# A change to a kernel

A Trainium2 kernel in raw Bass. Each change is traced through the code before it is run; then its result is given, and at the end why.

## The inputs

From the reference program:

~~~python
kernel_name = 'mk_gnn_ffn_d1_gnn_r8_50ce30'
~~~

The reference program's inputs, by name, type and shape:

~~~text
x: float32 [6250, 256]
src: int32 [200000]
dst: int32 [200000]
edge_weight: float32 [200000]
edge_weight_n2: float32 [200000]
L0_gnn_gamma: float32 [256]
L0_gnn_beta: float32 [256]
L0_gnn_W_in: float32 [256, 256]
L0_gnn_b_in: float32 [256]
L0_gnn_W_out: float32 [256, 256]
L0_gnn_b_out: float32 [256]
L0_gnn_W_x2i: float32 [512, 512]
L0_gnn_b_x2i: float32 [512]
L0_gnn_W_h2h: float32 [256, 512]
L0_ffn_attention_mask: float32 [8, 1, 1, 512]
L0_ffn_wr: float32 [256, 1]
L0_ffn_br: float32 [1]
L0_ffn_w1: float32 [256, 1024]
L0_ffn_b1: float32 [1024]
L0_ffn_w2: float32 [1024, 256]
L0_ffn_b2: float32 [256]
~~~

## The kernel

This version passes the check below.

~~~python
import numpy as np
import concourse.bass as bass
from concourse import mybir
from contextlib import ExitStack
P = 128
EPS = 1e-5
def gnn_ffn(nc, x, src, dst, iw, ow, gamma, beta, w_in, b_in, w_out, b_out, w_x2i, b_x2i, w_h2h,
            wr, br, w1, b1, w2, b2, out):
    f32, bf16, i32 = mybir.dt.float32, mybir.dt.bfloat16, mybir.dt.int32
    ALU, ACT, AX = mybir.AluOpType, mybir.ActivationFunctionType, mybir.AxisListType
    NODES, D = x.shape
    EDGES = src.shape[0]
    H = w1.shape[1]
    NB = -(-NODES // P)
    LAST = NODES - (NB - 1) * P
    NPAD = NB * P
    TILES = -(-EDGES // P)
    FULL = EDGES // P
    TAIL = EDGES - FULL * P
    G = 4
    GROUPS = -(-(TILES + NB - 1) // G)
    GROUPS += GROUPS % 2
    EC = -(-(GROUPS * G + G) // P)
    NT = EC * P
    CF, REST = FULL // P, FULL % P
    assert EC == CF + 1 and TILES < NT
    TOPK = max(1, NODES // 2) - 1
    XC = 7
    NX = NB // XC
    assert NX * XC == NB and D == 2 * P
    HC = H // P
    records = nc.dram_tensor("edge_records", [NT, 4 * P], f32, kind="Internal").ap()
    feat_in_table = nc.dram_tensor("feat_in_table", [NPAD, D], f32, kind="Internal").ap()
    a_out_tables = [nc.dram_tensor(f"a_out_table{k}", [NPAD + P, D], f32, kind="Internal").ap() for k in range(G)]
    block_list = nc.dram_tensor("pair_blocks", [NT], i32, kind="Internal").ap()
    with ExitStack() as ctx:
        def sem(name):
            return ctx.enter_context(nc.semaphore(name))
        node_h = ctx.enter_context(nc.sbuf_tensor("node_h", [P, NB, D], f32))
        node_f = ctx.enter_context(nc.sbuf_tensor("node_f", [P, NB, D], f32))
        node_a = ctx.enter_context(nc.sbuf_tensor("node_a", [P, NB, D], f32))
        WORK = 15400
        work = ctx.enter_context(nc.sbuf_tensor("work", [P, WORK], f32))
        banks = [ctx.enter_context(nc.psum_tensor(f"bank{i}", [P, 512], f32)) for i in range(8)]
        class Cut:
            def __init__(self, tensor, words, at=0):
                self.tensor, self.words, self.at = tensor, words, at
            def take(self, n):
                a = self.tensor[:, self.at:self.at + n]
                self.at += n
                assert self.at <= self.words, self.at
                return a
        fixed = Cut(work, WORK)
        ident = fixed.take(P)
        ones = fixed.take(P)
        lower = fixed.take(P)
        number = fixed.take(NT // P)
        spare_row = fixed.take(1)
        col_b = fixed.take(P // 2).bitcast(bf16)
        flags = fixed.take(4)
        WORDS_FIXED = fixed.at
        cut = Cut(work, WORK, WORDS_FIXED)
        pair_src = cut.take(NT)
        pair_iw = cut.take(NT)
        pair_ow = cut.take(NT)
        pair_dloc = cut.take(NT // 2).bitcast(bf16)
        pair_block = cut.take(NT).bitcast(i32)
        ring_at = cut.at
        hot = [cut.take(G * P).rearrange("p (u n) -> p u n", u=G) for _ in range(2)]
        hot_iw = [cut.take(G * P).rearrange("p (u n) -> p u n", u=G) for _ in range(2)]
        same_ow = [cut.take(G * P).rearrange("p (u n) -> p u n", u=G) for _ in range(2)]
        eq = cut.take(G * P).rearrange("p (u n) -> p u n", u=G)
        mix = cut.take(G * P).rearrange("p (u n) -> p u n", u=G)
        rows = [cut.take(D) for _ in range(G)]
        out_rows = [cut.take(G * D) for _ in range(2)]
        gather_idx = [cut.take(G).bitcast(i32) for _ in range(2)]
        scatter_idx = [cut.take(G).bitcast(i32) for _ in range(2)]
        earlier = [cut.take(G) for _ in range(2)]
        spare = cut.take(G)
        pre = Cut(work, WORK, ring_at)
        w_io = pre.take(2 * 2 * D).rearrange("p (k n) -> p k n", k=2)
        b_io = pre.take(2 * D)
        gamma_b = pre.take(D)
        beta_b = pre.take(D)
        mean_b = pre.take(D)
        scale_b = pre.take(D)
        tmp_b = pre.take(D)
        sq = [pre.take(D) for _ in range(2)]
        hT = [pre.take(D).rearrange("p (k n) -> p k n", k=2) for _ in range(2)]
        fi_stage = [pre.take(D) for _ in range(2)]
        assert pre.at <= WORK
        stats = node_a[:, 0:2, :].rearrange("p a b -> p (a b)")[:, 0:NB * 6].rearrange("p (t s) -> p t s", t=NB)
        mv = node_a[:, 2, 0:NB * 2].rearrange("p (t s) -> p t s", t=NB)
        rstd = node_a[:, 3, 0:NB]
        edge = Cut(node_f[:, :, :].rearrange("p t d -> p (t d)"), NB * D)
        src_i = edge.take(NT).bitcast(i32).rearrange("p (c e) -> p c e", e=P)
        dst_i = edge.take(NT).bitcast(i32).rearrange("p (c e) -> p c e", e=P)
        iw_f = edge.take(NT).rearrange("p (c e) -> p c e", e=P)
        ow_f = edge.take(NT).rearrange("p (c e) -> p c e", e=P)
        keys = edge.take(NT)
        diag = edge.take(NT).rearrange("p (c e) -> p c e", e=P)
        junk = edge.take(NT)
        key_i = edge.take(EC).bitcast(i32)
        key_f = edge.take(EC)
        tile_f = edge.take(EC)
        tile_i = edge.take(EC).bitcast(i32)
        blk_f = edge.take(EC)
        blk_i = edge.take(EC).bitcast(i32)
        blk_off = edge.take(EC)
        edge2 = Cut(node_a[:, :, :].rearrange("p t d -> p (t d)"), NB * D, 4 * D)
        rec = edge2.take(EC * 4 * P).rearrange("p (c e f) -> p c e f", c=EC, f=4)
        const_ready = sem("const_ready")
        const_dep = sem("const_dep")
        pads_ready = sem("pads_ready")
        edges_in = sem("edges_in")
        x_in = sem("x_in")
        x_pad = sem("x_pad")
        params_in = sem("params_in")
        rec_int = sem("rec_int")
        rec_flt = sem("rec_flt")
        rec_saved = sem("rec_saved")
        diag_ready = sem("diag_ready")
        keys_row = sem("keys_row")
        dve = sem("dve")
        tiles_known = sem("tiles_known")
        blocks_known = sem("blocks_known")
        block_saved = sem("block_saved")
        block_row = sem("block_row")
        rec_back = sem("rec_back")
        dloc_ready = sem("dloc_ready")
        recT = sem("recT")
        rec_done = sem("rec_done")
        node_a_free = sem("node_a_free")
        node_a_zero = sem("node_a_zero")
        tables_zero = sem("tables_zero")
        var_ready = sem("var_ready")
        std_ready = sem("std_ready")
        xhat_ready = sem("xhat_ready")
        colsum = sem("colsum")
        centered = sem("centered")
        sq_ready = sem("sq_ready")
        sq_used = sem("sq_used")
        cvar_ready = sem("cvar_ready")
        cstd_ready = sem("cstd_ready")
        h_ready = sem("h_ready")
        hT_psum = sem("hT_psum")
        hT_ready = sem("hT_ready")
        feat_psum = sem("feat_psum")
        feat_ready = sem("feat_ready")
        fi_saved = [sem(f"fi_saved{i}") for i in range(2)]
        diag_done = sem("diag_done")
        bcast_done = sem("bcast_done")
        sel_done = sem("sel_done")
        sel_own = sem("sel_own")
        gidx_ready = sem("gidx_ready")
        sidx_ready = sem("sidx_ready")
        idx_own = sem("idx_own")
        issued = sem("issued")
        post_own = sem("post_own")
        mix_psum = sem("mix_psum")
        mix_ready = sem("mix_ready")
        out_psum = sem("out_psum")
        out_ready = sem("out_ready")
        in_psum = sem("in_psum")
        in_added = sem("in_added")
        gathered = [sem(f"gathered{u}") for u in range(G)]
        scattered = [sem(f"scattered{u}") for u in range(G)]
        post = Cut(work, WORK, WORDS_FIXED)
        wx = post.take(4 * 2 * D).rearrange("p (k n) -> p k n", k=4)
        wh = post.take(2 * 2 * D).rearrange("p (k n) -> p k n", k=2)
        w1_s = post.take(2 * H).rearrange("p (k n) -> p k n", k=2)
        w2_s = post.take(HC * D).rearrange("p (k n) -> p k n", k=HC)
        bx_b = post.take(2 * D)
        b2_b = post.take(D)
        wr_b = post.take(D)
        br_b = post.take(1)
        b1_c = post.take(HC)
        w_all = post.take(NB)
        small = post.take(NB * 8).rearrange("p (k t) -> p k t", k=8)
        minus_half = post.take(1)
        st6 = [post.take(6) for _ in range(2)]
        mv2 = [post.take(2) for _ in range(2)]
        rs2 = [post.take(1) for _ in range(2)]
        upper = post.take(P)
        u32s = post.take(8).bitcast(i32)
        cnts = post.take(2)
        acc_t = post.take(G * D).rearrange("p (k d) -> p k d", k=G)
        x_t = post.take(D)
        ao = post.take(D)
        aT = post.take(6 * P).rearrange("p (k n) -> p k n", k=6)
        gates = post.take(2 * D)
        th = post.take(2 * D)
        x1 = post.take(D)
        xn = post.take(D)
        assert post.at <= WORK, post.at
        ffn = Cut(node_h[:, :, :].rearrange("p t d -> p (t d)"), NB * D)
        hid = [ffn.take(HC * 512).rearrange("p (k n) -> p k n", k=HC) for _ in range(2)]
        y_t = [ffn.take(D) for _ in range(2)]
        o_t = [ffn.take(D) for _ in range(2)]
        main_done = sem("main_done")
        post_w = sem("post_w")
        acc_in_s = sem("acc_in_s")
        acc_used = sem("acc_used")
        xr_in = sem("xr_in")
        pool_sum = sem("pool_sum")
        ao_ready = sem("ao_ready")
        trans6 = sem("trans6")
        aT_ready = sem("aT_ready")
        gate_psum = sem("gate_psum")
        gate_in = sem("gate_in")
        gate_out = sem("gate_out")
        var2 = sem("var2")
        rs2_ready = sem("rs2_ready")
        xn_ready = sem("xn_ready")
        xnT_psum = sem("xnT_psum")
        xnT_ready = sem("xnT_ready")
        pconst = sem("pconst")
        pconst_dep = sem("pconst_dep")
        w_done = sem("w_done")
        w_padded = sem("w_padded")
        cnt_ready = sem("cnt_ready")
        tot_ready = sem("tot_ready")
        hid_psum = sem("hid_psum")
        hid_ready = sem("hid_ready")
        y_psum = sem("y_psum")
        y_taken = sem("y_taken")
        o_ready = sem("o_ready")
        o_saved = [sem(f"o_saved{i}") for i in range(2)]
        THRESH_ROUNDS = 32
        FG = -(-NB // 4)
        nblk = [min(4, NB - 4 * g) for g in range(FG)]
        block = ctx.enter_context(nc.Block())
        @block.sync
        def _(sp):
            sp.wait_ge(pads_ready, 4)
            for a, s in ((src, src_i), (dst, dst_i), (iw, iw_f), (ow, ow_f)):
                sp.dma_start(s[:, 0:CF, :], a[0:CF * P * P].rearrange("(c q e) -> q c e", q=P, e=P)).then_inc(edges_in, 16)
                sp.dma_start(s[0:REST, CF, :], a[CF * P * P:FULL * P].rearrange("(q e) -> q e", e=P)).then_inc(edges_in, 16)
                sp.dma_start(s[REST:REST + 1, CF, 0:TAIL], a[FULL * P:EDGES].rearrange("(q e) -> q e", q=1)).then_inc(edges_in, 16)
            sp.wait_ge(x_pad, 1)
            whole = x[0:(NB - 1) * P, :].rearrange("(t p) d -> p t d", p=P)
            for c in range(NX):
                n = min(XC, NB - 1 - c * XC)
                sp.dma_start(node_h[:, c * XC:c * XC + n, :], whole[:, c * XC:c * XC + n, :]).then_inc(x_in, 16)
            sp.dma_start(node_h[0:LAST, NB - 1, :], x[(NB - 1) * P:NODES, :]).then_inc(x_in, 16)
            sp.wait_ge(rec_int, 2)
            sp.wait_ge(rec_flt, 2)
            sp.dma_start(records.rearrange("(c q) f -> q c f", q=P), rec.rearrange("p c e f -> p c (e f)")).then_inc(rec_saved, 16)
            sp.wait_ge(blocks_known, 1)
            with nc.allow_non_contiguous_dma(reason="one word per pair"):
                sp.dma_start(block_list.rearrange("(c q) -> q c", q=P), blk_i).then_inc(block_saved, 16)
            sp.wait_ge(block_saved, 16)
            sp.dma_start(pair_block[0:1, :], block_list.rearrange("(a n) -> a n", a=1)).then_inc(block_row, 16)
            sp.wait_ge(node_a_zero, 1)
            for t in a_out_tables:
                sp.dma_start(t[0:NPAD, :].rearrange("(t p) d -> p t d", p=P), node_a[:, :, :]).then_inc(tables_zero, 16)
                sp.dma_start(t[NPAD:NPAD + P, :], node_a[:, 0, :]).then_inc(tables_zero, 16)
            for t in range(NB):
                sp.wait_ge(feat_ready, t + 1)
                sp.dma_start(feat_in_table[t * P:(t + 1) * P, :], fi_stage[t % 2]).then_inc(fi_saved[t % 2], 16)
            sp.wait_ge(main_done, 3)
            sp.dma_start(wx, w_x2i.rearrange("(k p) n -> p k n", p=P)).then_inc(post_w, 16)
            sp.dma_start(wh, w_h2h.rearrange("(k p) n -> p k n", p=P)).then_inc(post_w, 16)
            sp.dma_start(w1_s, w1.rearrange("(k p) n -> p k n", p=P)).then_inc(post_w, 16)
            sp.dma_start(w2_s, w2.rearrange("(k p) n -> p k n", p=P)).then_inc(post_w, 16)
            sp.dma_start(bx_b, b_x2i.partition_broadcast(P)).then_inc(post_w, 16)
            sp.dma_start(b2_b, b2.partition_broadcast(P)).then_inc(post_w, 16)
            sp.dma_start(wr_b, wr.rearrange("d o -> (o d)").partition_broadcast(P)).then_inc(post_w, 16)
            sp.dma_start(br_b, br.partition_broadcast(P)).then_inc(post_w, 16)
            with nc.allow_non_contiguous_dma(reason="b1 by hidden unit"):
                sp.dma_start(b1_c, b1.rearrange("(k p) -> p k", p=P)).then_inc(post_w, 16)
            for t in range(NB):
                n = P if t < NB - 1 else LAST
                if t:
                    sp.wait_ge(acc_used, 2 * t)
                for k in range(G):
                    sp.dma_start(acc_t[:, k, :], a_out_tables[k][t * P:(t + 1) * P, :]).then_inc(acc_in_s, 16)
                sp.dma_start(x_t[0:n, :], x[t * P:t * P + n, :]).then_inc(xr_in, 16)
            for t in range(NB):
                n = P if t < NB - 1 else LAST
                sp.wait_ge(o_ready, t + 1)
                sp.dma_start(out[t * P:t * P + n, :], o_t[t % 2][0:n, :]).then_inc(o_saved[t % 2], 16)
            sp.wait_ge(o_saved[0], 16 * ((NB + 1) // 2))
            sp.wait_ge(o_saved[1], 16 * (NB // 2))
        @block.gpsimd
        def _(pool):
            pool.memset(src_i[:, CF, :], 0).then_inc(pads_ready, 1)
            pool.memset(dst_i[:, CF, :], NPAD - 1).then_inc(pads_ready, 1)
            pool.memset(iw_f[:, CF, :], 0.0).then_inc(pads_ready, 1)
            pool.memset(ow_f[:, CF, :], 0.0).then_inc(pads_ready, 1)
            pool.memset(node_h[:, NB - 1, :], 0.0).then_inc(x_pad, 1)
            pool.memset(ident, 0.0).then_inc(const_dep, 1)
            pool.memset(lower, 1.0).then_inc(const_dep, 1)
            pool.memset(ones, 1.0).then_inc(const_ready, 1)
            pool.iota(number, pattern=[[P, EC]], base=0, channel_multiplier=1,
                      allow_small_or_imprecise_dtypes=True).then_inc(const_ready, 1)
            pool.iota(spare_row, pattern=[[0, 1]], base=NPAD, channel_multiplier=1,
                      allow_small_or_imprecise_dtypes=True).then_inc(const_ready, 1)
            pool.iota(col_b, pattern=[[1, P]], base=0, channel_multiplier=0,
                      allow_small_or_imprecise_dtypes=True).then_inc(const_ready, 1)
            pool.wait_ge(const_dep, 2)
            pool.affine_select(out=ident, in_=ident, pattern=[[-1, P]], compare_op=ALU.not_equal, fill=1.0,
                               base=0, channel_multiplier=1).then_inc(const_ready, 1)
            pool.affine_select(out=lower, in_=lower, pattern=[[-1, P]], compare_op=ALU.is_gt, fill=0.0,
                               base=0, channel_multiplier=1).then_inc(const_ready, 1)
            pool.wait_ge(tiles_known, 1)
            pool.wait_ge(rec_saved, 16)
            for c in range(EC):
                pool.indirect_dma_start(rec[:, c, :, :].rearrange("p e f -> p (e f)"), None, records,
                                        bass.IndirectOffsetOnAxis(tile_i[:, c:c + 1], 0)).then_inc(rec_back, 16)
            pool.wait_ge(node_a_free, 1)
            pool.memset(node_a[:, :, :], 0.0).then_inc(node_a_zero, 1)
            pool.wait_ge(tables_zero, 32 * G)
            pool.wait_ge(fi_saved[0], 16 * ((NB + 1) // 2))
            pool.wait_ge(fi_saved[1], 16 * (NB // 2))
            def gather(g, h, u, first):
                pool.wait_ge(gidx_ready, g + 1)
                if not first:
                    pool.wait_ge(in_psum, G * (g - 1) + u + 1)
                pool.sem_inc(issued, 1)
                pool.indirect_dma_start(rows[u], None, feat_in_table,
                                        bass.IndirectOffsetOnAxis(gather_idx[h][:, u:u + 1], 0)).then_inc(gathered[u], 16)
            def scatter(g, h, u, first):
                pool.wait_ge(sidx_ready, g + 1)
                pool.wait_ge(out_ready, G * g + u + 1)
                if not first:
                    pool.wait_ge(scattered[u], 16 * g)
                pool.sem_inc(issued, 1)
                pool.indirect_dma_start(a_out_tables[u], bass.IndirectOffsetOnAxis(scatter_idx[h][:, u:u + 1], 0),
                                        out_rows[h][:, u * D:(u + 1) * D], None, compute_op=ALU.add).then_inc(scattered[u], 16)
            def turn_of(g, h, first):
                for u in range(G):
                    gather(g, h, u, False)
                    scatter(g - 1, 1 - h, u, first)
            for u in range(G):
                gather(0, 0, u, True)
            turn_of(1, 1, True)
            with pool.Fori(1, GROUPS // 2) as turn:
                for h in range(2):
                    turn_of(turn * 2 + h, h, False)
            for u in range(G):
                scatter(GROUPS - 1, 1, u, False)
            for u in range(G):
                pool.wait_ge(scattered[u], 16 * GROUPS)
            pool.memset(flags[:, 2:3], 0.0).then_inc(main_done, 1)
            pool.wait_ge(main_done, 3)
            pool.memset(upper, 1.0).then_inc(pconst_dep, 1)
            pool.memset(minus_half, -0.5).then_inc(pconst_dep, 1)
            pool.wait_ge(pconst_dep, 2)
            pool.affine_select(out=upper, in_=upper, pattern=[[1, P]], compare_op=ALU.is_gt, fill=0.0,
                               base=0, channel_multiplier=-1).then_inc(pconst, 1)
            for t in range(NB):
                pool.wait_ge(acc_in_s, 16 * G * (t + 1))
                pool.tensor_tensor(out=acc_t[:, 0, :], in0=acc_t[:, 0, :], in1=acc_t[:, 1, :], op=ALU.add).then_inc(pool_sum, 1)
                pool.tensor_tensor(out=acc_t[:, 2, :], in0=acc_t[:, 2, :], in1=acc_t[:, 3, :], op=ALU.add).then_inc(pool_sum, 1)
                pool.wait_ge(var2, t + 1)
                pool.tensor_tensor(out=rs2[t % 2], in0=mv2[t % 2][:, 1:2], in1=minus_half, op=ALU.pow).then_inc(rs2_ready, 1)
            pool.wait_ge(w_done, 1)
            pool.affine_select(out=w_all, in_=w_all, pattern=[[-P, NB]], compare_op=ALU.is_ge, fill=-3.0e38,
                               base=NODES - 1, channel_multiplier=-1).then_inc(w_padded, 1)
        @block.scalar
        def _(act):
            with nc.allow_non_contiguous_dma(reason="parameters"):
                act.dma_start(w_io[:, :, 0:D], w_in.rearrange("(k p) n -> p k n", p=P)).then_inc(params_in, 16)
                act.dma_start(w_io[:, :, D:2 * D], w_out.rearrange("(k p) n -> p k n", p=P)).then_inc(params_in, 16)
                act.dma_start(b_io[:, 0:D], b_in.partition_broadcast(P)).then_inc(params_in, 16)
                act.dma_start(b_io[:, D:2 * D], b_out.partition_broadcast(P)).then_inc(params_in, 16)
                act.dma_start(gamma_b, gamma.partition_broadcast(P)).then_inc(params_in, 16)
                act.dma_start(beta_b, beta.partition_broadcast(P)).then_inc(params_in, 16)
            act.wait_ge(edges_in, 16 * 12)
            nc.scalar.activation(rec[:, :, :, 2], iw_f, ACT.Copy).then_inc(rec_flt, 1)
            nc.scalar.activation(rec[:, :, :, 3], ow_f, ACT.Copy).then_inc(rec_flt, 1)
            for c in range(EC):
                act.wait_ge(recT, c + 1)
                b = banks[4 + c % 4]
                s = slice(c * P, (c + 1) * P)
                nc.scalar.activation(pair_src[:, s], b[:, 0:P], ACT.Copy)
                nc.scalar.activation(pair_dloc[:, s], b[:, P:2 * P], ACT.Copy)
                nc.scalar.activation(pair_iw[:, s], b[:, 2 * P:3 * P], ACT.Copy)
                nc.scalar.activation(pair_ow[:, s], b[:, 3 * P:4 * P], ACT.Copy).then_inc(rec_done, 1)
            act.wait_ge(var_ready, 1)
            nc.scalar.activation(rstd, rstd, ACT.Sqrt).then_inc(std_ready, 1)
            for t in range(NB):
                act.wait_ge(centered, t // XC + 1)
                if t >= 2:
                    act.wait_ge(sq_used, t - 1)
                nc.scalar.activation(sq[t % 2], node_h[:, t, :], ACT.Square).then_inc(sq_ready, 1)
            act.wait_ge(cvar_ready, 1)
            nc.scalar.activation(tmp_b, tmp_b, ACT.Sqrt).then_inc(cstd_ready, 1)
            for t in range(NB):
                act.wait_ge(hT_psum, t + 1)
                if t >= 2:
                    act.wait_ge(feat_psum, t - 1)
                nc.scalar.activation(hT[t % 2], banks[t % 2][:, 0:D].rearrange("p (k n) -> p k n", k=2),
                                     ACT.Copy).then_inc(hT_ready, 1)
            def group(g, h, first):
                act.wait_ge(mix_psum, g + 1)
                if not first:
                    act.wait_ge(out_psum, G * g)
                nc.scalar.activation(mix, banks[1][:, :].rearrange("p (u n) -> p u n", u=G), ACT.Copy).then_inc(mix_ready, 1)
                for u in range(0, G, 2):
                    act.wait_ge(out_psum, G * g + u + 2)
                    if first is False:
                        act.wait_ge(scattered[u], 16 * (g - 1))
                        act.wait_ge(scattered[u + 1], 16 * (g - 1))
                    nc.scalar.activation(out_rows[h][:, u * D:(u + 2) * D], banks[2 + u // 2][:, :],
                                         ACT.Copy).then_inc(out_ready, 2)
            group(0, 0, True)
            group(1, 1, None)
            with act.Fori(1, GROUPS // 2) as turn:
                for h in range(2):
                    group(turn * 2 + h, h, False)
            for t in range(NB):
                act.wait_ge(trans6, t + 1)
                if t:
                    act.wait_ge(gate_psum, t)
                nc.scalar.activation(aT[:, 0:4, :], banks[0][:, :].rearrange("p (k n) -> p k n", k=4), ACT.Copy)
                nc.scalar.activation(aT[:, 4:6, :], banks[1][:, 0:2 * P].rearrange("p (k n) -> p k n", k=2),
                                     ACT.Copy).then_inc(aT_ready, 1)
                act.wait_ge(gate_in, t + 1)
                nc.scalar.activation(th[:, 0:D], gates[:, 0:D], ACT.Tanh, scale=0.5)
                nc.scalar.activation(th[:, D:2 * D], gates[:, D:2 * D], ACT.Tanh).then_inc(gate_out, 1)
                act.wait_ge(xnT_psum, t + 1)
                nc.scalar.activation(node_a[:, t, :], banks[3][:, 0:D], ACT.Copy).then_inc(xnT_ready, 1)
            k = 0
            for g in range(FG):
                n = nblk[g] * P
                for c in range(HC):
                    act.wait_ge(hid_psum, k + 1)
                    if g >= 2 and c == 0:
                        act.wait_ge(y_psum, 4 * (g - 1))
                    nc.scalar.activation(hid[g % 2][:, c, 0:n], banks[4 + k % 2][:, 0:n], ACT.Gelu_apprx_tanh,
                                         bias=b1_c[:, c:c + 1]).then_inc(hid_ready, 1)
                    k += 1
        @block.vector
        def _(v):
            chain = [0]
            def own(ins):
                chain[0] += 1
                ins.then_inc(dve, 1)
                v.wait_ge(dve, chain[0])
            v.wait_ge(edges_in, 16 * 12)
            nc.vector.tensor_copy(rec[:, :, :, 0], src_i).then_inc(rec_int, 1)
            nc.vector.tensor_copy(rec[:, :, :, 1], dst_i).then_inc(rec_int, 1)
            own(nc.vector.tensor_scalar(key_i, dst_i[:, :, 0], 7, None, ALU.logical_shift_right))
            v.wait_ge(const_ready, 6)
            own(nc.vector.tensor_tensor(key_f, key_i, number, ALU.add))
            own(nc.vector.memset(key_f[0:1, 0:1], 0.0))
            nc.vector.tensor_tensor(diag, ident.unsqueeze(1).to_broadcast([P, EC, P]),
                                    key_f.unsqueeze(2).to_broadcast([P, EC, P]), ALU.mult).then_inc(diag_ready, 1)
            v.wait_ge(keys_row, 1)
            for b in range(4):
                n = min(512, NT - 512 * b)
                ins = nc.vector.tensor_copy(keys[:, 512 * b:512 * b + n], banks[b][:, 0:n])
            own(ins)
            for c in range(EC):
                own(nc.vector.tensor_scalar(junk, keys, number[:, c:c + 1], 0.0, ALU.is_le, ALU.add,
                                            accum_out=tile_f[:, c:c + 1]))
            own(nc.vector.tensor_scalar(tile_f, tile_f, -1.0, None, ALU.add))
            nc.vector.tensor_copy(tile_i, tile_f).then_inc(tiles_known, 1)
            own(nc.vector.tensor_tensor(blk_f, number, tile_f, ALU.subtract))
            nc.vector.tensor_copy(blk_i, blk_f).then_inc(blocks_known, 1)
            own(nc.vector.tensor_scalar(blk_off, blk_f, float(P), None, ALU.mult))
            v.wait_ge(rec_back, 16 * EC)
            nc.vector.tensor_tensor(rec[:, :, :, 1], rec[:, :, :, 1], blk_off.unsqueeze(2).to_broadcast([P, EC, P]),
                                    ALU.subtract).then_inc(dloc_ready, 1)
            v.wait_ge(x_in, 16 * (NX + 1))
            for t in range(NB):
                ins = nc.vector.bn_stats(stats[:, t, :], node_h[:, t, :])
            own(ins)
            for t in range(NB):
                ins = nc.vector.bn_aggr(mv[:, t, :], stats[:, t, :])
            own(ins)
            nc.vector.tensor_scalar(rstd, mv[:, :, 1], EPS, None, ALU.add).then_inc(var_ready, 1)
            v.wait_ge(std_ready, 1)
            own(nc.vector.reciprocal(rstd, rstd))
            for t in range(NB):
                nc.vector.tensor_scalar(node_h[:, t, :], node_h[:, t, :], mv[:, t, 0:1], rstd[:, t:t + 1],
                                        ALU.subtract, ALU.mult).then_inc(xhat_ready, 1)
            v.wait_ge(params_in, 16 * 6)
            v.wait_ge(colsum, 1)
            own(nc.vector.tensor_scalar(mean_b, banks[0][:, 0:D], 1.0 / NODES, None, ALU.mult))
            v.wait_ge(xhat_ready, NB)
            for c in range(NX):
                s = node_h[:, c * XC:(c + 1) * XC, :]
                nc.vector.tensor_tensor(s, s, mean_b.unsqueeze(1).to_broadcast([P, XC, D]),
                                        ALU.subtract).then_inc(centered, 1)
            v.wait_ge(colsum, 2)
            nc.vector.tensor_scalar(tmp_b, banks[1][:, 0:D], 1.0 / NODES, EPS, ALU.mult, ALU.add).then_inc(cvar_ready, 1)
            v.wait_ge(cstd_ready, 1)
            own(nc.vector.reciprocal(scale_b, tmp_b))
            own(nc.vector.tensor_tensor(scale_b, scale_b, gamma_b, ALU.mult))
            v.wait_ge(sq_ready, NB)
            for c in range(NX):
                s = node_h[:, c * XC:(c + 1) * XC, :]
                own(nc.vector.tensor_tensor(s, s, scale_b.unsqueeze(1).to_broadcast([P, XC, D]), ALU.mult))
                nc.vector.tensor_tensor(s, s, beta_b.unsqueeze(1).to_broadcast([P, XC, D]),
                                        ALU.add).then_inc(h_ready, 1)
            v.wait_ge(rec_done, EC)
            nc.vector.memset(flags[:, 0:1], 0.0).then_inc(node_a_free, 1)
            for t in range(NB):
                v.wait_ge(feat_psum, t + 1)
                b = banks[2 + t % 2]
                if t >= 2:
                    v.wait_ge(fi_saved[t % 2], 16 * (t // 2))
                nc.vector.tensor_tensor(node_f[:, t, :], b[:, D:2 * D], b_io[:, D:2 * D], ALU.add)
                nc.vector.tensor_tensor(fi_stage[t % 2], b[:, 0:D], b_io[:, 0:D], ALU.add).then_inc(feat_ready, 1)
            v.wait_ge(fi_saved[0], 16 * ((NB + 1) // 2))
            v.wait_ge(fi_saved[1], 16 * (NB // 2))
            v.wait_ge(node_a_zero, 1)
            def cols(a, g):
                return a[:, bass.ds(g * G, G)]
            def wide(a):
                return a.unsqueeze(2).to_broadcast([P, G, P])
            def rows4(a):
                return a.unsqueeze(1).to_broadcast([P, G, P])
            def spread(g, first):
                if not first:
                    v.wait_ge(sel_own, 4 * g)
                nc.vector.tensor_tensor(eq, rows4(ident), wide(cols(pair_src, g)), ALU.mult).then_inc(diag_done, 1)
            def select(g, h, first):
                if not first:
                    v.wait_ge(in_psum, G * (g - 1))
                nc.vector.tensor_scalar(gather_idx[h], cols(pair_src, g), 0.0, None, ALU.add).then_inc(gidx_ready, 1)
                nc.vector.tensor_tensor(hot[h], rows4(col_b), wide(cols(pair_dloc, g)), ALU.is_equal).then_inc(sel_own, 1)
                v.wait_ge(bcast_done, g + 1)
                nc.vector.tensor_tensor(eq, banks[0][:, :].rearrange("p (u n) -> p u n", u=G), wide(cols(pair_src, g)),
                                        ALU.is_equal).then_inc(sel_own, 1)
                v.wait_ge(sel_own, 4 * g + 2)
                nc.vector.tensor_tensor(hot_iw[h], hot[h], wide(cols(pair_iw, g)), ALU.mult)
                nc.vector.tensor_tensor(same_ow[h], eq, wide(cols(pair_ow, g)), ALU.mult).then_inc(sel_done, 1)
                v.wait_ge(sel_done, g + 1)
                nc.vector.tensor_tensor(eq, eq, rows4(lower), ALU.mult).then_inc(sel_own, 1)
                v.wait_ge(sel_own, 4 * g + 3)
                nc.vector.tensor_reduce(earlier[h], eq, AX.X, ALU.max).then_inc(sel_own, 1)
                v.wait_ge(sel_own, 4 * g + 4)
            def index(g, h, first):
                if first is False:
                    for u in range(G):
                        v.wait_ge(scattered[u], 16 * (g - 1))
                nc.vector.tensor_scalar(spare, earlier[h], spare_row[:, 0:1], None, ALU.mult).then_inc(idx_own, 1)
                v.wait_ge(idx_own, g + 1)
                nc.vector.tensor_tensor(scatter_idx[h], spare, cols(pair_src, g), ALU.max).then_inc(sidx_ready, 1)
            def add(g, blocks):
                for u in range(G):
                    v.wait_ge(in_psum, G * g + u // 2 * 2 + 2)
                    if not (isinstance(g, int) and g == 0 and u == 0):
                        v.wait_ge(in_added, G * g + u)
                    a = node_a[:, bass.ds(blocks[u], 1), :].rearrange("p a d -> p (a d)")
                    nc.vector.tensor_tensor(a, a, banks[4 + u // 2][:, (u % 2) * D:(u % 2 + 1) * D],
                                            ALU.add).then_inc(in_added, 1)
            def load_blocks(g):
                return [v.value_load(pair_block[0:1, bass.ds(g * G + u, 1)], min_val=0, max_val=NB - 1) for u in range(G)]
            def turn_of(g, h, first):
                spread(g + 1, False)
                select(g + 1, 1 - h, first)
                index(g, h, first)
                add(g, load_blocks(g))
            v.wait_ge(rec_done, EC)
            v.wait_ge(block_row, 16)
            spread(0, True)
            select(0, 0, True)
            turn_of(0, 0, True)
            turn_of(1, 1, None)
            with v.Fori(1, GROUPS // 2) as turn:
                for h in range(2):
                    turn_of(turn * 2 + h, h, False)
            nc.vector.memset(flags[:, 1:2], 0.0).then_inc(main_done, 1)
            v.wait_ge(post_w, 16 * 9)
            v.wait_ge(main_done, 3)
            post = [0]
            def link(ins):
                post[0] += 1
                ins.then_inc(post_own, 1)
                v.wait_ge(post_own, post[0])
            for t in range(NB):
                v.wait_ge(pool_sum, 2 * t + 2)
                if t:
                    v.wait_ge(trans6, t)
                nc.vector.tensor_tensor(ao, acc_t[:, 0, :], acc_t[:, 2, :], ALU.add).then_inc(ao_ready, 1)
                v.wait_ge(gate_psum, t + 1)
                nc.vector.tensor_tensor(gates, banks[2][:, :], bx_b, ALU.add).then_inc(gate_in, 1)
                v.wait_ge(gate_out, t + 1)
                new = th[:, D:2 * D]
                link(nc.vector.tensor_tensor(x1, node_h[:, t, :], new, ALU.subtract))
                link(nc.vector.scalar_tensor_tensor(x1, th[:, 0:D], 1.0, x1, ALU.add, ALU.mult))
                link(nc.vector.scalar_tensor_tensor(x1, x1, 0.5, new, ALU.mult, ALU.add))
                v.wait_ge(xr_in, 16 * (t + 1))
                n = P if t < NB - 1 else LAST
                link(nc.vector.tensor_tensor(x1[0:n, :], x1[0:n, :], x_t[0:n, :], ALU.add))
                link(nc.vector.bn_stats(st6[t % 2], x1))
                link(nc.vector.bn_aggr(mv2[t % 2], st6[t % 2]))
                nc.vector.tensor_scalar(mv2[t % 2][:, 1:2], mv2[t % 2][:, 1:2], EPS, None, ALU.add).then_inc(var2, 1)
                v.wait_ge(rs2_ready, t + 1)
                if t:
                    v.wait_ge(xnT_psum, t)
                nc.vector.tensor_scalar(xn, x1, mv2[t % 2][:, 0:1], rs2[t % 2], ALU.subtract, ALU.mult).then_inc(xn_ready, 1)
                v.wait_ge(xn_ready, t + 1)
                link(nc.vector.scalar_tensor_tensor(gates[:, 0:D], xn, 1.0, wr_b, ALU.mult, ALU.mult,
                                                    accum_out=w_all[:, t:t + 1]))
                nc.vector.tensor_tensor(node_f[:, t, :], x1, xn, ALU.add).then_inc(acc_used, 2)
            link(nc.vector.tensor_scalar(w_all, w_all, br_b, None, ALU.add))
            nc.vector.memset(flags[:, 3:4], 0.0).then_inc(w_done, 1)
            v.wait_ge(w_padded, 1)
            cur, cand, msk, bits = (u32s[:, k:k + 1] for k in range(4))
            link(nc.vector.memset(cur, 0))
            for r in range(THRESH_ROUNDS):
                bit = 1 << (31 - r)
                bit = bit - (1 << 32) if r == 0 else bit
                link(nc.vector.tensor_scalar(cand, cur, bit, None, ALU.bitwise_or))
                link(nc.vector.tensor_scalar(msk, cand, 31, None, ALU.arith_shift_right))
                link(nc.vector.tensor_scalar(msk, msk, -1, -(1 << 31), ALU.bitwise_xor, ALU.bitwise_or))
                link(nc.vector.tensor_tensor(bits, cand, msk, ALU.bitwise_xor))
                nc.vector.tensor_scalar(small[:, 0, :], w_all, bits.bitcast(f32), 0.0, ALU.is_ge, ALU.add,
                                        accum_out=cnts[:, 0:1]).then_inc(cnt_ready, 1)
                v.wait_ge(tot_ready, r + 1)
                link(nc.vector.tensor_scalar(msk, banks[6][:, 0:1], float(TOPK), -1.0, ALU.is_ge, ALU.mult))
                link(nc.vector.tensor_scalar(msk, msk, bit, None, ALU.bitwise_and))
                link(nc.vector.tensor_tensor(cur, cur, msk, ALU.bitwise_or))
            link(nc.vector.tensor_scalar(msk, cur, 31, None, ALU.arith_shift_right))
            link(nc.vector.tensor_scalar(msk, msk, -1, -(1 << 31), ALU.bitwise_xor, ALU.bitwise_or))
            link(nc.vector.tensor_tensor(bits, cur, msk, ALU.bitwise_xor))
            thr = bits.bitcast(f32)
            above, equal, incl, rank, pick = (small[:, k, :] for k in range(1, 6))
            link(nc.vector.tensor_scalar(above, w_all, thr, 0.0, ALU.is_gt, ALU.add, accum_out=cnts[:, 0:1]))
            nc.vector.tensor_scalar(equal, w_all, thr, None, ALU.is_equal).then_inc(cnt_ready, 1)
            v.wait_ge(tot_ready, THRESH_ROUNDS + 1)
            link(nc.vector.tensor_copy(pick, banks[6][:, 64:64 + NB]))
            link(nc.vector.memset(small[:, 6, :], 0.0))
            link(nc.vector.tensor_tensor_scan(incl, pick, small[:, 6, :], 0.0, ALU.add, ALU.add))
            link(nc.vector.tensor_tensor(incl, incl, pick, ALU.subtract))
            link(nc.vector.tensor_tensor(rank, incl, banks[6][:, 128:128 + NB], ALU.add))
            link(nc.vector.tensor_scalar(rank, rank, banks[6][:, 0:1], None, ALU.add))
            link(nc.vector.scalar_tensor_tensor(pick, rank, float(TOPK), equal, ALU.is_lt, ALU.mult))
            link(nc.vector.tensor_tensor(pick, pick, above, ALU.add))
            link(nc.vector.tensor_tensor(w_all, w_all, pick, ALU.mult))
            for t in range(NB):
                v.wait_ge(y_psum, t + 1)
                b = banks[2 + t % 2][:, 0:D]
                nc.vector.tensor_tensor(y_t[t % 2], b, b2_b, ALU.add).then_inc(y_taken, 1)
                v.wait_ge(y_taken, t + 1)
                if t >= 2:
                    v.wait_ge(o_saved[t % 2], 16 * (t // 2))
                nc.vector.scalar_tensor_tensor(o_t[t % 2], y_t[t % 2], w_all[:, t:t + 1], node_f[:, t, :],
                                               ALU.mult, ALU.add).then_inc(o_ready, 1)
        @block.tensor
        def _(pe):
            mm, tr = nc.tensor.matmul, nc.tensor.transpose
            pe.wait_ge(const_ready, 6)
            pe.wait_ge(diag_ready, 1)
            flat = diag.rearrange("p c e -> p (c e)")
            for b in range(4):
                n = min(512, NT - 512 * b)
                ins = mm(banks[b][:, 0:n], ones, flat[:, 512 * b:512 * b + n], start=True, stop=True)
            ins.then_inc(keys_row, 1)
            pe.wait_ge(dloc_ready, 1)
            for c in range(EC):
                if c >= 4:
                    pe.wait_ge(rec_done, c - 3)
                for f in range(4):
                    ins = tr(banks[4 + c % 4][:, f * P:(f + 1) * P], rec[:, c, :, f], ident)
                ins.then_inc(recT, 1)
            for t in range(NB):
                n = P if t < NB - 1 else LAST
                pe.wait_ge(xhat_ready, t + 1)
                ins = mm(banks[0][:, 0:D], ones[0:n, :], node_h[0:n, t, :], start=t == 0, stop=t == NB - 1)
            ins.then_inc(colsum, 1)
            for t in range(NB):
                n = P if t < NB - 1 else LAST
                pe.wait_ge(sq_ready, t + 1)
                ins = mm(banks[1][:, 0:D], ones[0:n, :], sq[t % 2][0:n, :], start=t == 0, stop=t == NB - 1)
                ins.then_inc(sq_used, 1)
            pe.wait_ge(sq_used, NB)
            pe.nop().then_inc(colsum, 1)
            pe.wait_ge(params_in, 16 * 6)
            pe.wait_ge(cvar_ready, 1)
            for t in range(NB):
                pe.wait_ge(h_ready, t // XC + 1)
                if t >= 2:
                    pe.wait_ge(hT_ready, t - 1)
                tr(banks[t % 2][:, 0:P], node_h[:, t, 0:P], ident)
                tr(banks[t % 2][:, P:2 * P], node_h[:, t, P:2 * P], ident).then_inc(hT_psum, 1)
                pe.wait_ge(hT_ready, t + 1)
                if t >= 2:
                    pe.wait_ge(feat_ready, t - 1)
                mm(banks[2 + t % 2][:, :], hT[t % 2][:, 0, :], w_io[:, 0, :], start=True, stop=False)
                mm(banks[2 + t % 2][:, :], hT[t % 2][:, 1, :], w_io[:, 1, :], start=False, stop=True).then_inc(feat_psum, 1)
            pe.wait_ge(feat_ready, NB)
            pe.wait_ge(block_row, 16)
            def src_rows(g):
                pe.wait_ge(diag_done, g + 1)
                mm(banks[0][:, :], ones, eq.rearrange("p u n -> p (u n)"), start=True, stop=True).then_inc(bcast_done, 1)
            def group(g, h, first, more=True):
                blocks = [pe.value_load(pair_block[0:1, bass.ds(g * G + u, 1)], min_val=0, max_val=NB - 1) for u in range(G)]
                pe.wait_ge(sel_done, g + 1)
                if not first:
                    pe.wait_ge(mix_ready, g)
                for u in range(G):
                    ins = mm(banks[1][:, u * P:(u + 1) * P], hot[h][:, u, :], same_ow[h][:, u, :], start=True, stop=True)
                ins.then_inc(mix_psum, 1)
                src_rows(g + 1)
                pe.wait_ge(mix_ready, g + 1)
                for u in range(G):
                    if not first and u % 2 == 0:
                        pe.wait_ge(out_ready, G * (g - 1) + u + 2)
                    f = node_f[:, bass.ds(blocks[u], 1), :].rearrange("p a d -> p (a d)")
                    mm(banks[2 + u // 2][:, (u % 2) * D:(u % 2 + 1) * D], mix[:, u, :], f,
                       start=True, stop=True).then_inc(out_psum, 1)
                for u in range(G):
                    pe.wait_ge(gathered[u], 16 * (g + 1))
                    if not first and u % 2 == 0:
                        pe.wait_ge(in_added, G * (g - 1) + u + 2)
                    mm(banks[4 + u // 2][:, (u % 2) * D:(u % 2 + 1) * D], hot_iw[h][:, u, :], rows[u],
                       start=True, stop=True).then_inc(in_psum, 1)
            src_rows(0)
            group(0, 0, True)
            group(1, 1, False)
            with pe.Fori(1, GROUPS // 2) as turn:
                for h in range(2):
                    group(turn * 2 + h, h, False)
            pe.wait_ge(in_psum, G * GROUPS)
            pe.nop().then_inc(main_done, 1)
            pe.wait_ge(main_done, 3)
            pe.wait_ge(post_w, 16 * 9)
            for t in range(NB):
                if t:
                    pe.wait_ge(aT_ready, t)
                for k in range(2):
                    tr(banks[0][:, k * P:(k + 1) * P], node_a[:, t, k * P:(k + 1) * P], ident)
                    tr(banks[1][:, k * P:(k + 1) * P], node_h[:, t, k * P:(k + 1) * P], ident)
                pe.wait_ge(ao_ready, t + 1)
                for k in range(2):
                    ins = tr(banks[0][:, (2 + k) * P:(3 + k) * P], ao[:, k * P:(k + 1) * P], ident)
                ins.then_inc(trans6, 1)
                pe.wait_ge(aT_ready, t + 1)
                if t:
                    pe.wait_ge(gate_in, t)
                for k in range(6):
                    ins = mm(banks[2][:, :], aT[:, k, :], wx[:, k, :] if k < 4 else wh[:, k - 4, :],
                             start=k == 0, stop=k == 5)
                ins.then_inc(gate_psum, 1)
                pe.wait_ge(xn_ready, t + 1)
                if t:
                    pe.wait_ge(xnT_ready, t)
                for k in range(2):
                    ins = tr(banks[3][:, k * P:(k + 1) * P], xn[:, k * P:(k + 1) * P], ident)
                ins.then_inc(xnT_psum, 1)
            for r in range(THRESH_ROUNDS):
                pe.wait_ge(cnt_ready, r + 1)
                mm(banks[6][:, 0:1], ones, cnts[:, 0:1], start=True, stop=True).then_inc(tot_ready, 1)
            pe.wait_ge(cnt_ready, THRESH_ROUNDS + 1)
            pe.wait_ge(pconst, 1)
            mm(banks[6][:, 0:1], ones, cnts[:, 0:1], start=True, stop=True)
            mm(banks[6][:, 64:64 + NB], ones, small[:, 2, :], start=True, stop=True)
            mm(banks[6][:, 128:128 + NB], upper, small[:, 2, :], start=True, stop=True).then_inc(tot_ready, 1)
            pe.wait_ge(xnT_ready, NB)
            k = 0
            y = 0
            for g in range(FG):
                n = nblk[g]
                for c in range(HC):
                    if k >= 2:
                        pe.wait_ge(hid_ready, k - 1)
                    for kk in range(2):
                        ins = mm(banks[4 + k % 2][:, 0:n * P], w1_s[:, kk, c * P:(c + 1) * P],
                                 node_a[:, 4 * g:4 * g + n, kk * P:(kk + 1) * P], start=kk == 0, stop=kk == 1)
                    ins.then_inc(hid_psum, 1)
                    k += 1
                pe.wait_ge(hid_ready, k)
                for b in range(n):
                    if y >= 2:
                        pe.wait_ge(y_taken, y - 1)
                    for c in range(HC):
                        ins = mm(banks[2 + y % 2][:, 0:D], hid[g % 2][:, c, b * P:(b + 1) * P],
                                 w2_s[:, c, :], start=c == 0, stop=c == HC - 1)
                    ins.then_inc(y_psum, 1)
                    y += 1
def kernel(x, src, dst, edge_weight, edge_weight_n2, L0_gnn_gamma, L0_gnn_beta, L0_gnn_W_in, L0_gnn_b_in,
           L0_gnn_W_out, L0_gnn_b_out, L0_gnn_W_x2i, L0_gnn_b_x2i, L0_gnn_W_h2h, L0_ffn_attention_mask,
           L0_ffn_wr, L0_ffn_br, L0_ffn_w1, L0_ffn_b1, L0_ffn_w2, L0_ffn_b2):
    import concourse.bacc as bacc
    from concourse.bass_utils import run_bass_kernel_spmd
    nc = bacc.Bacc("TRN2", target_bir_lowering=False, num_devices=1)
    given = dict(x=x, src=src, dst=dst, iw=edge_weight, ow=edge_weight_n2, gamma=L0_gnn_gamma, beta=L0_gnn_beta,
                 w_in=L0_gnn_W_in, b_in=L0_gnn_b_in, w_out=L0_gnn_W_out, b_out=L0_gnn_b_out, w_x2i=L0_gnn_W_x2i,
                 b_x2i=L0_gnn_b_x2i, w_h2h=L0_gnn_W_h2h, wr=L0_ffn_wr, br=L0_ffn_br, w1=L0_ffn_w1, b1=L0_ffn_b1,
                 w2=L0_ffn_w2, b2=L0_ffn_b2)
    arrays, args = {}, []
    for name, a in given.items():
        a = np.ascontiguousarray(a)
        arrays[f"{name}_dram"] = a
        args.append(nc.dram_tensor(f"{name}_dram", a.shape, mybir.dt.from_np(a.dtype), kind="ExternalInput").ap())
    args.append(nc.dram_tensor("out_dram", x.shape, mybir.dt.float32, kind="ExternalOutput").ap())
    gnn_ffn(nc, *args)
    return run_bass_kernel_spmd(nc, [arrays], core_ids=[0]).results[0]["out_dram"]
~~~

## The check

Each version is built for the chip and then run in the instruction-level simulator with its race detector on. The run must end, and the outputs must be finite and agree with the reference within bounds. A version can fail by a data race, a semaphore race, a deadlock, NaN or inf, wrong values, a read of memory that it has not written, or a refusal by the build. The simulator fills memory that was never written with NaN and refuses most reads of bytes that still belong to an earlier tile. The race detector takes semaphore waits and drains, with what follows from them, as order. Queue order serves between TensorE's matmuls and transposes, except in the row-tile case below; on another engine it does not order a compute instruction's write after an earlier compute instruction's read, whatever the distance. It also counts as data races, when nothing orders them, two engines on one PSUM bank and 32-partition quadrant, reads included; two matmuls from different row tiles of one tiling mode into one bank and quadrant; and two Pool instructions in which different Q7 cores both read or both write the same 16 partitions, the cores being counted from each operand's start partition. A wait on an engine's compute instruction covers its earlier compute instructions. Most reads of SBUF or PSUM bytes last written under another tensor's name are refused, padding included.

## Change 1, to the kernel above

~~~diff
--- before.py
+++ after.py
@@ -66,12 +66,12 @@
         pair_dloc = cut.take(NT // 2).bitcast(bf16)
         pair_block = cut.take(NT).bitcast(i32)
         ring_at = cut.at
-        hot = [cut.take(G * P).rearrange("p (u n) -> p u n", u=G) for _ in range(2)]
+        hot = cut.take(G * P).rearrange("p (u n) -> p u n", u=G)
         hot_iw = [cut.take(G * P).rearrange("p (u n) -> p u n", u=G) for _ in range(2)]
-        same_ow = [cut.take(G * P).rearrange("p (u n) -> p u n", u=G) for _ in range(2)]
+        same_ow = cut.take(G * P).rearrange("p (u n) -> p u n", u=G)
         eq = cut.take(G * P).rearrange("p (u n) -> p u n", u=G)
         mix = cut.take(G * P).rearrange("p (u n) -> p u n", u=G)
-        rows = [cut.take(D) for _ in range(G)]
+        rows = [[cut.take(D) for _ in range(G)] for _ in range(2)]
         out_rows = [cut.take(G * D) for _ in range(2)]
         gather_idx = [cut.take(G).bitcast(i32) for _ in range(2)]
         scatter_idx = [cut.take(G).bitcast(i32) for _ in range(2)]
@@ -163,7 +163,7 @@
         out_ready = sem("out_ready")
         in_psum = sem("in_psum")
         in_added = sem("in_added")
-        gathered = [sem(f"gathered{u}") for u in range(G)]
+        gathered = [[sem(f"gathered{h}{u}") for u in range(G)] for h in range(2)]
         scattered = [sem(f"scattered{u}") for u in range(G)]
         post = Cut(work, WORK, WORDS_FIXED)
         wx = post.take(4 * 2 * D).rearrange("p (k n) -> p k n", k=4)
@@ -316,10 +316,10 @@
             def gather(g, h, u, first):
                 pool.wait_ge(gidx_ready, g + 1)
                 if not first:
-                    pool.wait_ge(in_psum, G * (g - 1) + u + 1)
+                    pool.wait_ge(in_psum, G * (g - 2) + u + 1)
                 pool.sem_inc(issued, 1)
-                pool.indirect_dma_start(rows[u], None, feat_in_table,
-                                        bass.IndirectOffsetOnAxis(gather_idx[h][:, u:u + 1], 0)).then_inc(gathered[u], 16)
+                pool.indirect_dma_start(rows[h][u], None, feat_in_table,
+                                        bass.IndirectOffsetOnAxis(gather_idx[h][:, u:u + 1], 0)).then_inc(gathered[h][u], 16)
             def scatter(g, h, u, first):
                 pool.wait_ge(sidx_ready, g + 1)
                 pool.wait_ge(out_ready, G * g + u + 1)
@@ -328,16 +328,16 @@
                 pool.sem_inc(issued, 1)
                 pool.indirect_dma_start(a_out_tables[u], bass.IndirectOffsetOnAxis(scatter_idx[h][:, u:u + 1], 0),
                                         out_rows[h][:, u * D:(u + 1) * D], None, compute_op=ALU.add).then_inc(scattered[u], 16)
-            def turn_of(g, h, first):
+            def turn_of(g, h, first_gather, first_scatter):
                 for u in range(G):
-                    gather(g, h, u, False)
-                    scatter(g - 1, 1 - h, u, first)
+                    gather(g, h, u, first_gather)
+                    scatter(g - 1, 1 - h, u, first_scatter)
             for u in range(G):
                 gather(0, 0, u, True)
-            turn_of(1, 1, True)
+            turn_of(1, 1, True, True)
             with pool.Fori(1, GROUPS // 2) as turn:
                 for h in range(2):
-                    turn_of(turn * 2 + h, h, False)
+                    turn_of(turn * 2 + h, h, False, False)
             for u in range(G):
                 scatter(GROUPS - 1, 1, u, False)
             for u in range(G):
@@ -522,13 +522,15 @@
                 if not first:
                     v.wait_ge(in_psum, G * (g - 1))
                 nc.vector.tensor_scalar(gather_idx[h], cols(pair_src, g), 0.0, None, ALU.add).then_inc(gidx_ready, 1)
-                nc.vector.tensor_tensor(hot[h], rows4(col_b), wide(cols(pair_dloc, g)), ALU.is_equal).then_inc(sel_own, 1)
+                if not (isinstance(g, int) and g == 0):
+                    v.wait_ge(mix_psum, g)
+                nc.vector.tensor_tensor(hot, rows4(col_b), wide(cols(pair_dloc, g)), ALU.is_equal).then_inc(sel_own, 1)
                 v.wait_ge(bcast_done, g + 1)
                 nc.vector.tensor_tensor(eq, banks[0][:, :].rearrange("p (u n) -> p u n", u=G), wide(cols(pair_src, g)),
                                         ALU.is_equal).then_inc(sel_own, 1)
                 v.wait_ge(sel_own, 4 * g + 2)
-                nc.vector.tensor_tensor(hot_iw[h], hot[h], wide(cols(pair_iw, g)), ALU.mult)
-                nc.vector.tensor_tensor(same_ow[h], eq, wide(cols(pair_ow, g)), ALU.mult).then_inc(sel_done, 1)
+                nc.vector.tensor_tensor(hot_iw[h], hot, wide(cols(pair_iw, g)), ALU.mult)
+                nc.vector.tensor_tensor(same_ow, eq, wide(cols(pair_ow, g)), ALU.mult).then_inc(sel_done, 1)
                 v.wait_ge(sel_done, g + 1)
                 nc.vector.tensor_tensor(eq, eq, rows4(lower), ALU.mult).then_inc(sel_own, 1)
                 v.wait_ge(sel_own, 4 * g + 3)
@@ -690,13 +692,14 @@
             def src_rows(g):
                 pe.wait_ge(diag_done, g + 1)
                 mm(banks[0][:, :], ones, eq.rearrange("p u n -> p (u n)"), start=True, stop=True).then_inc(bcast_done, 1)
-            def group(g, h, first, more=True):
+            def group(turn, h, first):
+                g = turn * 2 + h
                 blocks = [pe.value_load(pair_block[0:1, bass.ds(g * G + u, 1)], min_val=0, max_val=NB - 1) for u in range(G)]
                 pe.wait_ge(sel_done, g + 1)
                 if not first:
                     pe.wait_ge(mix_ready, g)
                 for u in range(G):
-                    ins = mm(banks[1][:, u * P:(u + 1) * P], hot[h][:, u, :], same_ow[h][:, u, :], start=True, stop=True)
+                    ins = mm(banks[1][:, u * P:(u + 1) * P], hot[:, u, :], same_ow[:, u, :], start=True, stop=True)
                 ins.then_inc(mix_psum, 1)
                 src_rows(g + 1)
                 pe.wait_ge(mix_ready, g + 1)
@@ -707,17 +710,17 @@
                     mm(banks[2 + u // 2][:, (u % 2) * D:(u % 2 + 1) * D], mix[:, u, :], f,
                        start=True, stop=True).then_inc(out_psum, 1)
                 for u in range(G):
-                    pe.wait_ge(gathered[u], 16 * (g + 1))
+                    pe.wait_ge(gathered[h][u], 16 * (turn + 1))
                     if not first and u % 2 == 0:
                         pe.wait_ge(in_added, G * (g - 1) + u + 2)
-                    mm(banks[4 + u // 2][:, (u % 2) * D:(u % 2 + 1) * D], hot_iw[h][:, u, :], rows[u],
+                    mm(banks[4 + u // 2][:, (u % 2) * D:(u % 2 + 1) * D], hot_iw[h][:, u, :], rows[h][u],
                        start=True, stop=True).then_inc(in_psum, 1)
             src_rows(0)
             group(0, 0, True)
-            group(1, 1, False)
+            group(0, 1, False)
             with pe.Fori(1, GROUPS // 2) as turn:
                 for h in range(2):
-                    group(turn * 2 + h, h, False)
+                    group(turn, h, False)
             pe.wait_ge(in_psum, G * GROUPS)
             pe.nop().then_inc(main_done, 1)
             pe.wait_ge(main_done, 3)
~~~

### Trace

1. Hunks in order.
- Ring carving: `hot` and `same_ow` go from two copies to one; `rows` goes from 4 to 2x4 buffers of D words. Offsets behind `ring_at` move.
- Semaphores: `gathered[u]` becomes `gathered[h][u]`, four more.
- Pool `gather`: `in_psum` bound becomes `G * (g - 2) + u + 1`; destination is `rows[h][u]`.
- Pool `turn_of`: separate first flags; turn 1 gathers without the `in_psum` wait.
- Vector `select`: new `v.wait_ge(mix_psum, g)` before writing single `hot`; single `same_ow`.
- Tensor `group(turn, h, first)`: computes `g`, reads single `hot`/`same_ow`, waits `gathered[h][u]` at `16 * (turn + 1)`, reads `rows[h][u]`.

2. Space. Old words for hot through out_rows: 1024+1024+1024+512+512+1024+2048 = 7168. New: 512+1024+512+512+512+2048+2048 = 7168. `work` keeps its size and the index buffers keep their offsets. Four extra semaphores are a small addition against the 256 on the core, of which some are reserved; the printed names come to roughly a hundred.

3. Do the moved ring buffers collide with live `pre` buffers? Offsets from `ring_at`: w_io 0-1024, b_io 1024-1536, gamma 1536, beta 1792, mean 2048, scale 2304, tmp 2560-2816, sq 2816-3328, hT 3328-3840, fi_stage 3840-4352. New ring: hot 0-512, hot_iw 512-1536, same_ow 1536-2048, eq 2048-2560, mix 2560-3072, rows[0] 3072-4096, rows[1] 4096-5120.
- Vector writes to eq, hot, hot_iw and same_ow come after it waits `feat_psum` up to NB, so PE has finished with w_io and hT. Vector's own b_io reads precede `feat_ready`, on which SP saved `fi_stage`; Vector then waits both `fi_saved` totals. That carries the order back to its own reads.
- mean_b was read by the centering ops: ACT waited `centered`, Vector waited `sq_ready` NB. scale_b and beta_b reads precede `h_ready`, PE waited for it, and Vector waited `feat_psum`.
- ACT writes mix over tmp_b and part of sq after `mix_psum`, which follows `sel_done`, later than all of those.
- The gather into rows[0] covers sq's tail, hT and fi_stage[0]; Pool waits both `fi_saved` totals and `gidx_ready`, which Vector sets after `feat_psum` NB. rows[1] covers fi_stage[1], under the same waits.
All views belong to the one tensor `work`, so no name changes.

4. Rows reuse. Gather 0 fills rows[0]; gather 1 fills rows[1] with no earlier ring reader, so `first_gather` True is harmless. Gather 2, turn=1, h=0: waits `in_psum` >= 4*0+u+1, which is group 0's matmul u, the reader of rows[0][u]. Gather 3 waits 4+u+1, group 1's matmul u. Middle g=10: 32+u+1, group 8's matmul u. Last g=GROUPS-1 needs GROUPS-3. Each bound names exactly the previous user, and that matmul had itself waited for the previous gather's landing, so write after write is ordered too.

5. Gather semaphores. `gathered[h][u]` receives its (turn+1)-th 16 from g=2*turn+h. PE waits 16 at g=0 and g=1, 32 at g=2 and g=3. Can another DMA's partial increments fill this count? The next gather on that semaphore is g+2, issued only after `in_psum` G*g+u+1, after the wait and matmul. One DMA is in flight per semaphore, as the Trainium skill's DMA page asks ("Why a DMA increments its semaphore by 16 and not by 1").

6. Index buffers. With gathers now running further ahead, could `gather_idx[h]` be overwritten in flight? `select(g)` waits `in_psum` >= G*(g-1), so all group g-2 matmuls have run, each behind its gather. `select(2, 0, None)` waits 4, since `not None` is true. `select(1, 1, True)` writes the untouched copy. The same wait frees `hot_iw[h]` of g-2.

7. Single `hot`. Its readers are PE's mix matmuls and Vector's `hot_iw` multiply. `select(1)` waits `mix_psum` 1: all four mix matmuls of group 0, the increment being on the last. For the Vector reader at g-1, the later instruction `same_ow` increments `sel_done`, and `v.wait_ge(sel_done, g)` in that earlier select covers it. The write in `select(g)` is thus ordered after both. The multiply reads the new `hot` after `sel_own` 4g+2, which includes the write.

8. Single `same_ow`. Its only reader is the mix matmul of g-1, covered by the same `mix_psum` wait; its former write is covered by `sel_done`. In PE, `sel_done` g+1 covers hot, hot_iw and same_ow for group g. Can `select(g+1)` overwrite them before group g reads? No: for `hot` and `same_ow` it requires `mix_psum` g+1, and it writes the other copy of `hot_iw`.

9. Does the new wait close a cycle? Vector turn g, `select(g+1)`, needs PE group g's mix. That needs `sel_done` g+1 (given in the preceding select), `mix_ready` g (ACT group g-1), and the end of PE group g-1.
- ACT `mix_ready` g needs `out_psum` G*(g-1), already passed in PE group g-2.
- PE group g-1 also needs `diag_done` g+1 (spread(g), in Vector turn g-1), `out_ready` of g-2, `in_added` of g-2 (Vector turn g-2), and gathers g-1.
- The gathers interleave with scatters of g-2, which need `sidx_ready` g-1 from `index(g-2)` in Vector turn g-2, `out_ready` of g-2 and scatters of g-3. ACT group g-2 waits scatters through g-4, in Pool turn g-3.
Every item lies in an earlier Vector turn. The mix comes before `src_rows(g+1)` in PE, and that needs spread(g+1), issued before this wait. No cycle.

10. Ends of the loop. Vector's last turn runs `select(GROUPS)`, waiting `mix_psum` GROUPS, given by PE group GROUPS-1, and `bcast_done` GROUPS+1, given by `src_rows(GROUPS)`. First trip: `select(0)` skips the new wait through its isinstance test; `select(1)` has an int 1 and takes it. In Fori the value is turn*2+h+1, starting at 3 for turn=1, h=0, which matches `select(3)`.

11. PSUM and the post phase. Banks are written and read behind the old waits; `mix_psum` adds no PSUM access. Post buffers start after `main_done` 3: PE waited all `in_psum`, hence every gather has landed, and Pool waited all scatters. The extra rows[1] has no later reader.

12. Weighing: no fault was found. The riskiest access is the write of single `hot` in `select(g)`, beside PE's mix reads and Vector's own multiply. It is closed by `v.wait_ge(mix_psum, g)` together with `v.wait_ge(sel_done, g + 1)` of the previous group. The `rows[h][u]` refill is closed by `pool.wait_ge(in_psum, G * (g - 2) + u + 1)`. The forecast is a pass, with remaining doubt over builder resources.

Verdict before the run: it passes the check (chance of passing: 90 in 100).

### Result

The version passed the check.

## Why change 1 passed

A near version failed with a semaphore race:

~~~text
SemaphoreRace: PE (I-6089) waits for semaphore $155 gathered0 >= 16, which can be met by Pool (I-659) (incremented it to 16) and also by Pool (I-679) (incremented it to 32): on hardware the wait may pass after either.
~~~

From that version to this one:

~~~diff
--- before.py
+++ after.py
@@ -164,5 +164,5 @@
         in_psum = sem("in_psum")
         in_added = sem("in_added")
-        gathered = [sem(f"gathered{u}") for u in range(G)]
+        gathered = [[sem(f"gathered{h}{u}") for u in range(G)] for h in range(2)]
         scattered = [sem(f"scattered{u}") for u in range(G)]
         post = Cut(work, WORK, WORDS_FIXED)
@@ -320,5 +320,5 @@
                 pool.sem_inc(issued, 1)
                 pool.indirect_dma_start(rows[h][u], None, feat_in_table,
-                                        bass.IndirectOffsetOnAxis(gather_idx[h][:, u:u + 1], 0)).then_inc(gathered[u], 16)
+                                        bass.IndirectOffsetOnAxis(gather_idx[h][:, u:u + 1], 0)).then_inc(gathered[h][u], 16)
             def scatter(g, h, u, first):
                 pool.wait_ge(sidx_ready, g + 1)
@@ -693,5 +693,6 @@
                 pe.wait_ge(diag_done, g + 1)
                 mm(banks[0][:, :], ones, eq.rearrange("p u n -> p (u n)"), start=True, stop=True).then_inc(bcast_done, 1)
-            def group(g, h, first, more=True):
+            def group(turn, h, first):
+                g = turn * 2 + h
                 blocks = [pe.value_load(pair_block[0:1, bass.ds(g * G + u, 1)], min_val=0, max_val=NB - 1) for u in range(G)]
                 pe.wait_ge(sel_done, g + 1)
@@ -710,5 +711,5 @@
                        start=True, stop=True).then_inc(out_psum, 1)
                 for u in range(G):
-                    pe.wait_ge(gathered[u], 16 * (g + 1))
+                    pe.wait_ge(gathered[h][u], 16 * (turn + 1))
                     if not first and u % 2 == 0:
                         pe.wait_ge(in_added, G * (g - 1) + u + 2)
@@ -717,8 +718,8 @@
             src_rows(0)
             group(0, 0, True)
-            group(1, 1, False)
+            group(0, 1, False)
             with pe.Fori(1, GROUPS // 2) as turn:
                 for h in range(2):
-                    group(turn * 2 + h, h, False)
+                    group(turn, h, False)
             pe.wait_ge(in_psum, G * GROUPS)
             pe.nop().then_inc(main_done, 1)
~~~

The easiest place to break is completion counting for gathers. With two `rows` sets, gather 1 is issued with `first_gather` True, so no `in_psum` wait holds it behind group 0's matmuls, and gathers 0 and 1 for one `u` can be in flight together. In the near version both incremented `gathered[u]`. PE's wait for 16 could be met by Pool I-659, to 16, or by I-679, to 32, as the message says; these are likely gathers 0 and 1 of `u` 0.

This version increments `gathered[h][u]` and waits `16 * (turn + 1)`. The next gather on that semaphore, g+2, first waits `in_psum` at `G * g + u + 1`, which group g's matmul `u` gives only after its own gather wait. So one DMA per semaphore is in flight. In the kernel before the change the single semaphore was safe because gather g waited `G * (g - 1) + u + 1`.

The deciding rule, one semaphore per in-flight slot, comes from the Trainium skill's DMA page and agrees with the message: engines finish independently, so a later DMA's increments can fill an earlier count. Single `hot` and `same_ow` are kept by `v.wait_ge(mix_psum, g)` together with the previous `sel_done` wait. Their loss was not run.

The trace in hindsight. The forecast was right. Step 5 decided it: it asked whether another DMA could fill the count and closed that with the `in_psum` wait before gather g+2, the very point where the near version failed. Step 4 gives the refill bound it rests on. Step 2 did not list the semaphores, but a recount of the printed names gives 97, so its estimate holds. The pass settles the doubt over builder resources and, on the simulator, the cycle question of step 9. It settles nothing about the chip.

To carry over. When a DMA destination is double-buffered and the wait before the next issue is relaxed by one trip, check that the completion semaphore is split per buffer as well, unless the later DMA's increments are still ordered after the wait or after the increments it counted, and that with the split each wait's value counts only that buffer's DMAs.
